# Start-up rework: first x tile through the Vector transpose, W diagonal and id conversion on GpSimd, float32r warm-up matmuls, and reordered loads and first-pair work

A Trainium2 kernel in raw Bass, reviewed for correctness before it was run.

## The reference

~~~python
import numpy as np
import jax
import jax.numpy as jnp
def _softmax(x, axis=-1):
    return jax.nn.softmax(x, axis=axis)
def _gelu(x):
    return jax.nn.gelu(x, approximate=True)
def _silu(x):
    return jax.nn.silu(x)
def _sigmoid(x):
    return jax.nn.sigmoid(x)
def _layernorm(x, axis=-1, eps=1e-05):
    m = jnp.mean(x, axis=axis, keepdims=True)
    v = jnp.var(x, axis=axis, keepdims=True)
    return (x - m) / jnp.sqrt(v + eps)
def _scatter_add(tgt, idx, src, axis=0):
    return tgt.at[idx].add(src)
def _segment_sum(src, seg, n):
    return jax.ops.segment_sum(src, seg, n)
kernel_name = 'mk_cond_resid_d2_seqx_r8_f5f0dd'
def setup_inputs(seed: int=0):
    np.random.seed(seed)
    _w = jnp.asarray
    def _rec_inputs():
        import jax
        import jax.numpy as jnp
        _rk = jax.random.key(seed)
        x = -7.109e-05 + 0.9999 * jax.random.normal(jax.random.fold_in(_rk, 1), (64, 32, 512), jnp.float32)
        _lenS = 32 - jax.random.randint(jax.random.fold_in(_rk, 7), (64,), 0, max(1, 32 // 4) + 1, jnp.int32)
        _lenS2 = 32 - jax.random.randint(jax.random.fold_in(_rk, 8), (64,), 0, max(1, 32 // 4) + 1, jnp.int32)
        itok_B_0_15 = jax.random.randint(jax.random.fold_in(_rk, 11), (64,), 0, 16, jnp.int32)
        itok_B_0_2 = jax.random.randint(jax.random.fold_in(_rk, 12), (64,), 0, 3, jnp.int32)
        return (x, itok_B_0_15, itok_B_0_2)
    x, itok_B_0_15, itok_B_0_2 = _rec_inputs()
    def _L0_cond_setup():
        import jax, jax.numpy as jnp
        import numpy as np
        NUM_CONDITIONS = 16
        IN_CH = 32
        OUT_CH = 32
        B = 64
        T = 512
        key = jax.random.key(seed)
        k_x, k_w, k_c = jax.random.split(key, 3)
        x = jax.random.normal(k_x, (B, IN_CH, T), dtype=jnp.float32)
        bound = float(np.sqrt(6.0 / IN_CH))
        weights = jax.random.uniform(k_w, (NUM_CONDITIONS, IN_CH, OUT_CH), dtype=jnp.float32, minval=-bound, maxval=bound)
        condition = jax.random.randint(k_c, (B,), 0, NUM_CONDITIONS, dtype=jnp.int64)
        return {'x': x, 'weights': weights, 'condition': condition}
    _L0_cond_all = _L0_cond_setup()
    _L0_cond_in = {k: v for k, v in _L0_cond_all.items() if k in ('weights',)}
    del _L0_cond_all
    def _L1_cond_setup():
        import jax, jax.numpy as jnp
        import numpy as np
        B, S, D_IN, D_OUT = (4, 256, 512, 512)
        R, NUM_LABELERS = (32, 5)
        LORA_SCALING = 16 / 32
        key = jax.random.key(seed)
        k1, k2, k3, k4, k5 = jax.random.split(key, 5)
        x = jax.random.normal(k1, (B, S, D_IN), dtype=jnp.float32)
        labeler_index = jax.random.randint(k2, (B,), 0, NUM_LABELERS, dtype=jnp.int64)
        W = jax.random.normal(k3, (D_OUT, D_IN), dtype=jnp.float32) * 0.02
        lora_A = jax.random.normal(k4, (NUM_LABELERS, D_IN, R), dtype=jnp.float32) * 0.02
        lora_B_w = jax.random.normal(k5, (D_OUT, R), dtype=jnp.float32) * 0.02
        return {'x': x, 'labeler_index': labeler_index, 'W': W, 'lora_A': lora_A, 'lora_B_w': lora_B_w}
    _L1_cond_all = _L1_cond_setup()
    _L1_cond_in = {k: v for k, v in _L1_cond_all.items() if k in ('W', 'lora_A', 'lora_B_w')}
    del _L1_cond_all
    return {'x': x, 'itok_B_0_15': itok_B_0_15, 'itok_B_0_2': itok_B_0_2, 'L0_cond_weights': _L0_cond_in['weights'], 'L1_cond_W': _L1_cond_in['W'], 'L1_cond_lora_A': _L1_cond_in['lora_A'], 'L1_cond_lora_B_w': _L1_cond_in['lora_B_w']}
def reference(x, itok_B_0_15, itok_B_0_2, L0_cond_weights, L1_cond_W, L1_cond_lora_A, L1_cond_lora_B_w):
    import jax
    import jax.numpy as jnp
    def _L0_cond_ref(x, weights, condition):
        import jax, jax.numpy as jnp
        import numpy as np
        NUM_CONDITIONS = 16
        IN_CH = 32
        OUT_CH = 32
        B = 64
        T = 512
        W = weights[condition]
        return jnp.einsum('bct,bcd->bdt', x, W)
    def _L1_cond_ref(x, labeler_index, W, lora_A, lora_B_w):
        import jax, jax.numpy as jnp
        import numpy as np
        B, S, D_IN, D_OUT = (4, 256, 512, 512)
        R, NUM_LABELERS = (32, 5)
        LORA_SCALING = 16 / 32
        base = jnp.einsum('bsi,oi->bso', x, W)
        labelers_A = lora_A[labeler_index]
        low = jnp.einsum('bsi,bir->bsr', x, labelers_A)
        delta = jnp.einsum('bsr,or->bso', low, lora_B_w) * LORA_SCALING
        return base + delta
    x = x + _L0_cond_ref(x, L0_cond_weights, itok_B_0_15)
    x = x + _L1_cond_ref(x, itok_B_0_2, L1_cond_W, L1_cond_lora_A, L1_cond_lora_B_w)
    return x
_drawn_inputs = setup_inputs
def setup_inputs(seed=0):
    import zlib
    import numpy as np
    out = dict(_drawn_inputs(seed))
    spreads = {}
    factors = {}
    for name, (base, spread) in spreads.items():
        noise = np.random.default_rng([zlib.crc32(name.encode()), seed]).standard_normal(out[name].shape)
        drawn = base * np.exp(spread * noise) if base else spread * noise
        out[name] = jnp.asarray(drawn.astype(out[name].dtype))
    for name, factor in factors.items():
        out[name] = (out[name] * factor).astype(out[name].dtype)
    return out
~~~

## The kernel before

This version passed the check below.

~~~python
from contextlib import ExitStack
import concourse.bass as bass
from concourse import mybir
F32 = mybir.dt.float32
F32R = mybir.dt.float32r
I32 = mybir.dt.int32
ALU = mybir.AluOpType
COPY = mybir.ActivationFunctionType.Copy
P = 128
def conditioned_lora_kernel(nc, x, cond, label, W0, W, A, Bw, out):
    B, S, T = x.shape
    NL, _, R = A.shape
    O = W.shape[0]
    BT = P // S
    TILES = B // BT
    PAIRS = TILES // 2
    C = T // P
    OC = O // P
    Q = P // R
    ROWS = 2 * P
    WARM = 7
    H = O // 2
    W_ORDER = (1, 0, 3, 2)
    LOOPS = PAIRS // 2 - 1
    assert S == R == 32 and NL == Q + 1 and T == O == 512
    J = T // Q
    assert J == P and C == J // R and C == Q
    x_pair = x.rearrange("(k b) s (q j) -> k q s b j", b=2 * BT, q=Q)
    x_tile = x.rearrange("(k b) s t -> k (b s) t", b=BT)
    A_cols = A.rearrange("l (p c) r -> p l (c r)", c=C)
    out_pair = out.rearrange("(k u b) s t -> k (b s) u t", u=2, b=BT)
    out_tile = out.rearrange("(k b) s t -> k (b s) t", b=BT)
    W0_rows = W0.rearrange("n c d -> (n c) d")
    with ExitStack() as ctx:
        def sb(name, shape, dt=F32):
            return ctx.enter_context(nc.sbuf_tensor(name, shape, dt))
        def ps(name, shape):
            return ctx.enter_context(nc.psum_tensor(name, shape, F32))
        def sem(name):
            return ctx.enter_context(nc.semaphore(name))
        warm = sb("warm", [P, P])
        ident = sb("ident", [P, P])
        fold_id = sb("fold_id", [P, R])
        fold_parts = sb("fold_parts", [P, 2, 2, 2, R])
        fold_to = sb("fold_to", [P, 2, 2, 2, R], F32R)
        block = sb("block", [P, BT])
        p_num = sb("p_num", [P, 1])
        group = sb("group", [P, 1])
        row_of = sb("row_of", [P, 1])
        ids_i = sb("ids_i", [1, 2, B], I32)
        ids_r = sb("ids_r", [1, 2, B], F32R)
        ones_r = sb("ones_r", [1, P], F32R)
        ids_all = sb("ids_all", [P, 2, B])
        w0_row = sb("w0_row", [P, TILES], I32)
        keep = sb("keep", [P, B])
        w_sb = sb("w_sb", [P, OC, T])
        a_sb = sb("a_sb", [P, NL, C, R])
        bw_sb = sb("bw_sb", [P, OC, R])
        a_rep = sb("a_rep", [P, C, 2, 2, R], F32R)
        bw_rep = sb("bw_rep", [P, OC, 2, 2, R], F32R)
        a_stack = sb("a_stack", [P, T], F32R)
        b_stack = sb("b_stack", [P, O], F32R)
        a_diff = sb("a_diff", [P, C, Q, R])
        ad_hi = sb("ad_hi", [P, C, Q, R], F32R)
        ad_lo = sb("ad_lo", [P, C, Q, R], F32R)
        m_hi = sb("m_hi", [P, C, O], F32R)
        m_lo = sb("m_lo", [P, C, O], F32R)
        w0_sel = sb("w0_sel", [P, TILES, S])
        x_rows = sb("x_rows", [P, 2, T])
        x_sb = sb("x_sb", [P, 2, 2, BT, J])
        xt = sb("xt", [P, 2, C, P])
        xt_hi = sb("xt_hi", [P, 2, C, ROWS], F32R)
        xt_lo = sb("xt_lo", [P, 2, C, ROWS], F32R)
        mix = sb("mix", [P, 2, 2, S])
        diag = sb("diag", [P, 2, 2, BT, S])
        diag_hi = sb("diag_hi", [P, 2, 2, BT, S], F32R)
        diag_lo = sb("diag_lo", [P, 2, 2, BT, S], F32R)
        u_hi = sb("u_hi", [P, 2, O], F32R)
        u_lo = sb("u_lo", [P, 2, O], F32R)
        kept = sb("kept", [P, ROWS])
        kept_hi = sb("kept_hi", [P, ROWS], F32R)
        kept_lo = sb("kept_lo", [P, ROWS], F32R)
        low_stack = sb("low_stack", [P, ROWS], F32R)
        y_sb = sb("y_sb", [P, TILES, O])
        p_u = [ps(f"p_u{i}", [P, O]) for i in range(4)]
        p_y = [ps(f"p_y{i}", [P, O]) for i in range(2)]
        p_low = ps("p_low", [P, O])
        p_fold = ps("p_fold", [P, O])
        s_cond_in = sem("s_cond_in")
        s_label_in = sem("s_label_in")
        s_bw_in = sem("s_bw_in")
        s_a0_in = sem("s_a0_in")
        s_a_in = sem("s_a_in")
        s_w_in = [sem(f"s_w_in{i}") for i in range(OC)]
        s_rows_in = [sem(f"s_rows_in{i}") for i in range(2)]
        s_x_in = [sem(f"s_x_in{i}") for i in range(2)]
        s_w0_in = [sem(f"s_w0_in{i}") for i in range(2)]
        s_y_out = sem("s_y_out")
        s_warm = sem("s_warm")
        s_pool = sem("s_pool")
        s_dve = sem("s_dve")
        s_group = sem("s_group")
        s_ids = sem("s_ids")
        s_ids_all = sem("s_ids_all")
        s_ids_sb = sem("s_ids_sb")
        s_keep = sem("s_keep")
        s_row_of = sem("s_row_of")
        s_w0_row = sem("s_w0_row")
        s_diag = sem("s_diag")
        s_diag_right = sem("s_diag_right")
        s_adiff = sem("s_adiff")
        s_adhi = sem("s_adhi")
        s_adlo = sem("s_adlo")
        s_rep = sem("s_rep")
        s_bT = sem("s_bT")
        s_aT = sem("s_aT")
        s_b_stack = sem("s_b_stack")
        s_a_stack = sem("s_a_stack")
        s_rows_t = sem("s_rows_t")
        s_m = sem("s_m")
        s_mhi = sem("s_mhi")
        s_mlo = sem("s_mlo")
        s_xt = sem("s_xt")
        s_xhi = sem("s_xhi")
        s_xlo = sem("s_xlo")
        s_diag32 = sem("s_diag32")
        s_diaghi = sem("s_diaghi")
        s_diaglo = sem("s_diaglo")
        s_low = sem("s_low")
        s_kept = sem("s_kept")
        s_kepthi = sem("s_kepthi")
        s_keptlo = sem("s_keptlo")
        s_fold = sem("s_fold")
        s_stack = sem("s_stack")
        s_u = sem("s_u")
        s_uhi = sem("s_uhi")
        s_ulo = sem("s_ulo")
        s_y = sem("s_y")
        s_y_copied = sem("s_y_copied")
        s_last = sem("s_last")
        left, right = slice(0, H), slice(H, O)
        halves = (left, right)
        blk = ctx.enter_context(nc.Block())
        @blk.sync
        def _(sp):
            def load(p, slot):
                for q in range(Q):
                    sp.dma_start(x_sb[R * q:R * (q + 1), slot].rearrange("s u b j -> s (u b) j"),
                                 x_pair[p, q]).then_inc(s_x_in[slot], 16)
            def store(p):
                sp.wait_ge(s_y_copied, 2 * p + 2)
                sp.dma_start(out_pair[p], y_sb[:, bass.ds(2 * p, 2)]).then_inc(s_y_out, 16)
            sp.dma_start(bw_sb[:], Bw.rearrange("(o p) r -> p o r", p=P)).then_inc(s_bw_in, 16)
            sp.dma_start(w_sb[:, 0], W[0:P, :]).then_inc(s_w_in[0], 16)
            sp.dma_start(x_rows[:, 0], x_tile[0]).then_inc(s_rows_in[0], 16)
            sp.dma_start(ids_i[:, 0], cond.unsqueeze(0)).then_inc(s_cond_in, 16)
            sp.dma_start(ids_i[:, 1], label.unsqueeze(0)).then_inc(s_label_in, 16)
            sp.dma_start(w_sb[:, 2], W[2 * P:3 * P, :]).then_inc(s_w_in[2], 16)
            sp.dma_start(x_rows[:, 1], x_tile[1]).then_inc(s_rows_in[1], 16)
            sp.dma_start(a_sb[:, 1:NL].rearrange("p l c r -> p l (c r)"), A_cols[:, 1:NL]).then_inc(s_a_in, 16)
            load(1, 1)
            load(2, 0)
            with sp.Fori(0, LOOPS - 1) as g:
                for slot in (1, 0):
                    sp.wait_ge(s_xt, 2 * (2 * g + 2 - slot))
                    load(2 * g + 4 - slot, slot)
                    store(2 * g + 1 - slot)
            sp.wait_ge(s_xt, 2 * (PAIRS - 3))
            load(PAIRS - 1, 1)
            store(PAIRS - 4)
            store(PAIRS - 3)
            store(PAIRS - 2)
            sp.wait_ge(s_y_copied, TILES - 1)
            sp.dma_start(out_tile[TILES - 2], y_sb[:, TILES - 2]).then_inc(s_y_out, 16)
            sp.wait_ge(s_last, 2)
            sp.dma_start(out_tile[TILES - 1], y_sb[:, TILES - 1]).then_inc(s_y_out, 16)
            sp.wait_ge(s_y_out, 16 * (PAIRS + 1))
        @blk.gpsimd
        def _(pool):
            nc.gpsimd.iota(p_num[:], pattern=[[0, 1]], base=0, channel_multiplier=1,
                           allow_small_or_imprecise_dtypes=True).then_inc(s_pool, 1)
            pool.wait_ge(s_pool, 1)
            nc.gpsimd.memset(ident[:], 0.0).then_inc(s_pool, 1)
            pool.wait_ge(s_pool, 2)
            nc.gpsimd.affine_select(out=ident[:], in_=ident[:], compare_op=ALU.not_equal, fill=1.0, base=0,
                                    pattern=[[-1, P]], channel_multiplier=1).then_inc(s_pool, 1)
            pool.wait_ge(s_pool, 3)
            nc.gpsimd.memset(fold_id[:], 0.0).then_inc(s_pool, 1)
            for j in range(Q):
                pool.wait_ge(s_pool, 4 + j)
                nc.gpsimd.affine_select(out=fold_id[:], in_=fold_id[:], compare_op=ALU.not_equal, fill=1.0,
                                        base=-R * j, pattern=[[-1, R]], channel_multiplier=1).then_inc(s_pool, 1)
            for o in W_ORDER[2:]:
                pool.wait_ge(s_w_in[o], 16)
                w_diag = w_sb[:, o, P * o:P * (o + 1)]
                nc.gpsimd.tensor_tensor(w_diag, w_diag, ident[:], ALU.add).then_inc(s_diag_right, 1)
            def gather(t):
                nc.gpsimd.indirect_dma_start(
                    out=w0_sel[:, t, :], out_offset=None, in_=W0_rows,
                    in_offset=bass.IndirectOffsetOnAxis(ap=w0_row[:, t:t + 1], axis=0),
                ).then_inc(s_w0_in[t // 2 % 2], 16)
            pool.wait_ge(s_group, BT)
            pool.wait_ge(s_row_of, 1)
            pool.wait_ge(s_ids_sb, 1)
            cond_v = ids_all[:, 0].rearrange("p (k b) -> p b k", b=BT)
            pool.wait_ge(s_diag_right, 2)
            for j in range(BT):
                quad = slice(R * j, R * (j + 1))
                if j:
                    pool.wait_ge(s_w0_row, j)
                nc.gpsimd.tensor_scalar(w0_row[quad], cond_v[quad, j], float(S), row_of[quad, 0:1],
                                        ALU.mult, ALU.add).then_inc(s_w0_row, 1)
            pool.wait_ge(s_w0_row, BT)
            nc.gpsimd.tensor_scalar(keep[:], ids_all[:, 1], -1.0, group[:, 0:1], ALU.add,
                                    ALU.is_equal).then_inc(s_keep, 1)
            pool.wait_ge(s_keep, 1)
            pool.wait_ge(s_a0_in, 16)
            pool.wait_ge(s_a_in, 16)
            nc.gpsimd.tensor_tensor(a_diff[:], a_sb[:, 1:NL].rearrange("p l c r -> p c l r"),
                                    a_sb[:, 0].unsqueeze(2).broadcast_to([P, C, Q, R]),
                                    ALU.subtract).then_inc(s_adiff, 1)
            pool.wait_ge(s_w0_row, BT)
            gather(0)
            gather(1)
            pool.wait_ge(s_adiff, 1)
            pool.wait_ge(s_adhi, 1)
            nc.gpsimd.tensor_tensor(ad_lo[:], a_diff[:], ad_hi[:].bitcast(F32), ALU.subtract).then_inc(s_adlo, 1)
            for p in range(1, PAIRS):
                if p >= 2:
                    pool.wait_ge(s_diag32, p - 1)
                gather(2 * p)
                gather(2 * p + 1)
        @blk.scalar
        def _(act):
            act.dma_start(a_sb[:, 0].rearrange("p c r -> p (c r)"), A_cols[:, 0]).then_inc(s_a0_in, 16)
            act.dma_start(w_sb[:, 1], W[P:2 * P, :]).then_inc(s_w_in[1], 16)
            act.dma_start(w_sb[:, 3], W[3 * P:4 * P, :]).then_inc(s_w_in[3], 16)
            def split_rows(u, bank):
                act.wait_ge(s_rows_t, u + 1)
                nc.scalar.activation(xt_hi[:, 0, :, P * u:P * (u + 1)],
                                     bank[:].rearrange("p (c r) -> p c r", c=C), COPY).then_inc(s_xhi, 1)
            def split_x(t, slot, u):
                act.wait_ge(s_xt, t - 1)
                nc.scalar.activation(xt_hi[:, slot, :, P * u:P * (u + 1)], xt[:, u], COPY).then_inc(s_xhi, 1)
            def split_u(n, u, bank, cols=slice(0, O)):
                act.wait_ge(s_u, n + 1)
                nc.scalar.activation(u_hi[:, u, cols], bank[:, cols], COPY).then_inc(s_uhi, 1)
            def copy_y(t, bank):
                act.wait_ge(s_y, t + 1)
                nc.scalar.activation(y_sb[:, bass.ds(t, 1)], bank[:].unsqueeze(1), COPY).then_inc(s_y_copied, 1)
            def split_m(half, b):
                act.wait_ge(s_m, 2 * half + b + 1)
                nc.scalar.activation(m_hi[:, 2 * b:2 * b + 2, halves[half]],
                                     p_u[2 * half + b][:].rearrange("p (c o) -> p c o", c=2), COPY).then_inc(s_mhi, 1)
            act.wait_ge(s_bT, 1)
            nc.scalar.activation(b_stack[:], p_y[0][:], COPY, scale=0.5).then_inc(s_b_stack, 1)
            act.wait_ge(s_aT, 1)
            nc.scalar.activation(a_stack[:], p_y[1][:], COPY).then_inc(s_a_stack, 1)
            split_rows(0, p_low)
            split_m(0, 0)
            split_m(0, 1)
            split_rows(1, p_fold)
            split_m(1, 0)
            split_m(1, 1)
            act.wait_ge(s_adiff, 1)
            nc.scalar.activation(ad_hi[:], a_diff[:], COPY).then_inc(s_adhi, 1)
            def hi_kept(p):
                act.wait_ge(s_kept, p + 1)
                nc.scalar.activation(kept_hi[:], kept[:], COPY).then_inc(s_kepthi, 1)
            def stack_low(p):
                act.wait_ge(s_fold, p + 1)
                nc.scalar.activation(low_stack[:], p_fold[:, 0:ROWS], COPY).then_inc(s_stack, 1)
            def hi_diag(p, slot):
                act.wait_ge(s_diag32, p + 1)
                nc.scalar.activation(diag_hi[:, slot], diag[:, slot], COPY).then_inc(s_diaghi, 1)
            split_x(2, 1, 0)
            split_x(3, 1, 1)
            hi_diag(0, 0)
            hi_kept(0)
            stack_low(0)
            hi_kept(1)
            split_x(4, 0, 0)
            split_u(0, 0, p_y[0])
            split_u(1, 1, p_y[1])
            stack_low(1)
            hi_diag(1, 1)
            split_x(5, 0, 1)
            copy_y(0, p_u[0])
            copy_y(1, p_u[1])
            split_u(2, 0, p_u[2])
            split_u(3, 1, p_u[3])
            def pair(p, slot, last=False):
                hi_kept(p)
                copy_y(2 * p - 2, p_y[0])
                if not last:
                    split_x(2 * p + 2, 1 - slot, 0)
                copy_y(2 * p - 1, p_y[1])
                stack_low(p)
                if not last:
                    split_x(2 * p + 3, 1 - slot, 1)
                hi_diag(p, slot)
                if not last:
                    split_u(2 * p, 0, p_u[2 * slot])
                    split_u(2 * p + 1, 1, p_u[2 * slot + 1])
            with act.Fori(0, LOOPS - 1) as g:
                for slot in (0, 1):
                    pair(2 * g + 2 + slot, slot)
            pair(PAIRS - 2, 0)
            pair(PAIRS - 1, 1, last=True)
            split_u(TILES - 2, 1, p_u[3], left)
            split_u(TILES - 1, 0, p_u[2])
            split_u(TILES, 1, p_u[0], right)
            copy_y(TILES - 2, p_y[0])
        @blk.vector
        def _(dve):
            def transpose_x(slot, u):
                nc.vector.transpose(xt[:, u].rearrange("p c (b s) -> p c b s", s=S),
                                    x_sb[:, slot, u].rearrange("p b (i c) -> p c b i", c=C)).then_inc(s_xt, 1)
            def split_rows(u, bank):
                dve.wait_ge(s_xhi, u + 1)
                cols = slice(P * u, P * (u + 1))
                nc.vector.tensor_tensor(xt_lo[:, 0, :, cols], bank[:].rearrange("p (c r) -> p c r", c=C),
                                        xt_hi[:, 0, :, cols].bitcast(F32), ALU.subtract).then_inc(s_xlo, 1)
            def split_x(t, slot, u):
                dve.wait_ge(s_xhi, t + 1)
                cols = slice(P * u, P * (u + 1))
                nc.vector.tensor_tensor(xt_lo[:, slot, :, cols], xt[:, u], xt_hi[:, slot, :, cols].bitcast(F32),
                                        ALU.subtract).then_inc(s_xlo, 1)
            def split_u(n, u, bank, cols=slice(0, O)):
                dve.wait_ge(s_uhi, n + 1)
                nc.vector.tensor_tensor(u_lo[:, u, cols], bank[:, cols], u_hi[:, u, cols].bitcast(F32),
                                        ALU.subtract).then_inc(s_ulo, 1)
            def keep_low(p):
                dve.wait_ge(s_low, p + 1)
                labels = keep[:, bass.ds(2 * BT * p, 2 * BT)].unsqueeze(2).broadcast_to([P, 2 * BT, S])
                nc.vector.tensor_tensor(kept[:].rearrange("p (b s) -> p b s", s=S),
                                        p_low[:, 0:ROWS].rearrange("p (b s) -> p b s", s=S),
                                        labels, ALU.mult).then_inc(s_kept, 1)
            def split_low(p):
                dve.wait_ge(s_kepthi, p + 1)
                nc.vector.tensor_tensor(kept_lo[:], kept[:], kept_hi[:].bitcast(F32),
                                        ALU.subtract).then_inc(s_keptlo, 1)
            nc.vector.memset(warm[:], 1.0).then_inc(s_warm, 1)
            for j in range(BT):
                nc.vector.memset(group[R * j:R * (j + 1)], float(j)).then_inc(s_group, 1)
            nc.vector.memset(block[:], 0.0).then_inc(s_group, 1)
            nc.vector.memset(fold_parts[:], 0.0).then_inc(s_group, 1)
            dve.wait_ge(s_group, BT + 2)
            for j in range(BT):
                nc.vector.memset(block[R * j:R * (j + 1), j:j + 1], 1.0).then_inc(s_group, 1)
            dve.wait_ge(s_pool, 1)
            nc.vector.scalar_tensor_tensor(row_of[:], group[:], -float(R), p_num[:], ALU.mult,
                                           ALU.add).then_inc(s_row_of, 1)
            nc.vector.tensor_copy(ones_r[:], warm[0:1, :]).then_inc(s_ids, 1)
            dve.wait_ge(s_bw_in, 16)
            bw_two = bw_sb[:].unsqueeze(2).broadcast_to([P, OC, 2, R])
            nc.vector.tensor_copy(bw_rep[:, :, 0], bw_two).then_inc(s_rep, 1)
            dve.wait_ge(s_rep, 1)
            nc.vector.tensor_tensor(bw_rep[:, :, 1], bw_two, bw_rep[:, :, 0].bitcast(F32),
                                    ALU.subtract).then_inc(s_rep, 1)
            dve.wait_ge(s_a0_in, 16)
            a_two = a_sb[:, 0].unsqueeze(2).broadcast_to([P, C, 2, R])
            nc.vector.tensor_copy(a_rep[:, :, :, 0], a_two).then_inc(s_rep, 1)
            dve.wait_ge(s_rep, 3)
            nc.vector.tensor_tensor(a_rep[:, :, :, 1], a_two, a_rep[:, :, :, 0].bitcast(F32),
                                    ALU.subtract).then_inc(s_rep, 1)
            dve.wait_ge(s_pool, 3)
            for o in W_ORDER[:2]:
                dve.wait_ge(s_w_in[o], 16)
                w_diag = w_sb[:, o, P * o:P * (o + 1)]
                nc.vector.tensor_tensor(w_diag, w_diag, ident[:], ALU.add).then_inc(s_diag, 1)
            dve.wait_ge(s_pool, 4 + Q)
            for part in range(2):
                nc.vector.tensor_copy(fold_parts[:, part, :, part],
                                      fold_id[:].unsqueeze(1).broadcast_to([P, 2, R])).then_inc(s_group, 1)
            dve.wait_ge(s_group, 2 * BT + 4)
            nc.vector.tensor_copy(fold_to[:], fold_parts[:]).then_inc(s_group, 1)
            dve.wait_ge(s_cond_in, 16)
            dve.wait_ge(s_label_in, 16)
            nc.vector.tensor_copy(ids_r[:], ids_i[:]).then_inc(s_ids, 1)
            dve.wait_ge(s_ids_all, 1)
            nc.vector.tensor_copy(ids_all[:].rearrange("p u b -> p (u b)"), p_fold[:, 0:2 * B]).then_inc(s_ids_sb, 1)
            def split_m(half, b):
                dve.wait_ge(s_mhi, 2 * half + b + 1)
                two, cols = slice(2 * b, 2 * b + 2), halves[half]
                nc.vector.tensor_tensor(m_lo[:, two, cols], p_u[2 * half + b][:].rearrange("p (c o) -> p c o", c=2),
                                        m_hi[:, two, cols].bitcast(F32), ALU.subtract).then_inc(s_mlo, 1)
            split_rows(0, p_low)
            split_m(0, 0)
            split_m(0, 1)
            split_rows(1, p_fold)
            split_m(1, 0)
            split_m(1, 1)
            def spread(p, slot, used):
                dve.wait_ge(s_w0_in[slot], 32 * used)
                nc.vector.tensor_tensor(mix[:, slot], w0_sel[:, bass.ds(2 * p, 2)],
                                        fold_id[:].unsqueeze(1).broadcast_to([P, 2, S]), ALU.add).then_inc(s_dve, 1)
                dve.wait_ge(s_dve, p + 1)
                nc.vector.tensor_tensor(diag[:, slot], mix[:, slot].unsqueeze(2).broadcast_to([P, 2, BT, S]),
                                        block[:].unsqueeze(1).unsqueeze(3).broadcast_to([P, 2, BT, S]),
                                        ALU.mult).then_inc(s_diag32, 1)
            def split_diag(p, slot):
                dve.wait_ge(s_diaghi, p + 1)
                nc.vector.tensor_tensor(diag_lo[:, slot], diag[:, slot], diag_hi[:, slot].bitcast(F32),
                                        ALU.subtract).then_inc(s_diaglo, 1)
            dve.wait_ge(s_x_in[1], 16 * Q)
            transpose_x(1, 0)
            transpose_x(1, 1)
            split_x(2, 1, 0)
            split_x(3, 1, 1)
            spread(0, 0, used=1)
            dve.wait_ge(s_keep, 1)
            keep_low(0)
            split_low(0)
            split_diag(0, 0)
            dve.wait_ge(s_keptlo, 1)
            keep_low(1)
            split_low(1)
            dve.wait_ge(s_x_in[0], 16 * Q)
            transpose_x(0, 0)
            transpose_x(0, 1)
            split_x(4, 0, 0)
            split_u(0, 0, p_y[0])
            split_u(1, 1, p_y[1])
            spread(1, 1, used=1)
            split_x(5, 0, 1)
            split_diag(1, 1)
            split_u(2, 0, p_u[2])
            split_u(3, 1, p_u[3])
            def pair(p, slot, used, landed, last=False):
                keep_low(p)
                if not last:
                    dve.wait_ge(s_x_in[1 - slot], 16 * Q * landed)
                    transpose_x(1 - slot, 0)
                split_low(p)
                if not last:
                    transpose_x(1 - slot, 1)
                    split_x(2 * p + 2, 1 - slot, 0)
                spread(p, slot, used)
                if not last:
                    split_x(2 * p + 3, 1 - slot, 1)
                split_diag(p, slot)
                if not last:
                    split_u(2 * p, 0, p_u[2 * slot])
                    split_u(2 * p + 1, 1, p_u[2 * slot + 1])
            with dve.Fori(0, LOOPS - 1) as g:
                for slot in (0, 1):
                    pair(2 * g + 2 + slot, slot, used=g + 2, landed=g + 2)
            pair(PAIRS - 2, 0, used=PAIRS // 2, landed=PAIRS // 2)
            pair(PAIRS - 1, 1, used=PAIRS // 2, landed=None, last=True)
            split_u(TILES - 2, 1, p_u[3], left)
            split_u(TILES - 1, 0, p_u[2])
            split_u(TILES, 1, p_u[0], right)
            for i, (bank, cols) in enumerate(((p_y[1], left), (p_u[1], right))):
                dve.wait_ge(s_y, TILES + i)
                nc.vector.tensor_copy(y_sb[:, TILES - 1, cols], bank[:, cols]).then_inc(s_last, 1)
        @blk.tensor
        def _(pe):
            mm = nc.tensor.matmul
            def low_pair(slot, waits=False):
                for c in range(C):
                    mm(p_low[:, 0:ROWS], ad_hi[:, c], xt_hi[:, slot, c], start=(c == 0), stop=False)
                    mm(p_low[:, 0:ROWS], ad_hi[:, c], xt_lo[:, slot, c], start=False, stop=False)
                if waits:
                    pe.wait_ge(s_adlo, 1)
                for c in range(C):
                    last = mm(p_low[:, 0:ROWS], ad_lo[:, c], xt_hi[:, slot, c], start=False, stop=(c == C - 1))
                last.then_inc(s_low, 1)
            def main_tile(bank, slot, u, cols=slice(0, O), half=None):
                to = bank[:, cols]
                rows = slice(P * u, P * (u + 1))
                for c in range(C):
                    if half is not None:
                        pe.wait_ge(s_mlo, 2 * half + c // 2 + 1)
                    mm(to, xt_hi[:, slot, c, rows], m_hi[:, c, cols], start=(c == 0 and half != 1), stop=False)
                    mm(to, xt_hi[:, slot, c, rows], m_lo[:, c, cols], start=False, stop=False)
                    mm(to, xt_lo[:, slot, c, rows], m_hi[:, c, cols], start=False, stop=False)
            def fold_pair():
                mm(p_fold[:, 0:ROWS], fold_to[:, 0], kept_hi[:], start=True, stop=False)
                mm(p_fold[:, 0:ROWS], fold_to[:, 1], kept_lo[:], start=False, stop=True).then_inc(s_fold, 1)
            def delta_tile(bank, u, cols=slice(0, O)):
                mm(bank[:, cols], low_stack[:, P * u:P * (u + 1)], b_stack[:, cols],
                   start=False, stop=True).then_inc(s_u, 1)
            def mix_tile(n, slot, u, to, cols=slice(0, O)):
                pe.wait_ge(s_uhi, n + 1)
                mm(to[:, cols], diag_hi[:, slot, u], u_hi[:, u, cols], start=True, stop=False)
                mm(to[:, cols], diag_lo[:, slot, u], u_hi[:, u, cols], start=False, stop=False)
                pe.wait_ge(s_ulo, n + 1)
                mm(to[:, cols], diag_hi[:, slot, u], u_lo[:, u, cols], start=False, stop=True).then_inc(s_y, 1)
            def transpose_w(k):
                half, o = k // 2, W_ORDER[k]
                rows_t = w_sb[:, o].rearrange("p (t c) -> p c t", c=C)
                for c in range(C):
                    at = H * (c % 2) + P * (o % 2)
                    mm(p_u[2 * half + c // 2][:, at:at + P], rows_t[:, c], ident[:],
                       start=(k % 2 == 0 and c % 2 == 0), stop=False, is_transpose=True)
            def lora_half(half):
                for c in range(C):
                    last = mm(p_u[2 * half + c // 2][:, H * (c % 2):H * (c % 2 + 1)], a_stack[:, P * c:P * (c + 1)],
                              b_stack[:, halves[half]], start=False, stop=(c % 2 == 1))
                    if c % 2 == 1:
                        last.then_inc(s_m, 1)
            def transpose_rows(u, bank):
                pe.wait_ge(s_rows_in[u], 16)
                rows_t = x_rows[:, u].rearrange("p (t c) -> p c t", c=C)
                for c in range(C):
                    last = mm(bank[:, P * c:P * (c + 1)], rows_t[:, c], ident[:], start=(c == 0), stop=(c == C - 1),
                              is_transpose=True)
                last.then_inc(s_rows_t, 1)
            pe.wait_ge(s_warm, 1)
            for i in range(WARM):
                mm(p_low[:, 0:P], warm[:], warm[:], start=True, stop=True)
            def transpose_groups(bank, source):
                for c in range(C):
                    last = mm(bank[:, P * c:P * (c + 1)], source[:, c].bitcast(F32), ident[:], start=(c == 0),
                              stop=(c == C - 1), is_transpose=True)
                return last
            def spread_ids():
                pe.wait_ge(s_ids, 2)
                mm(p_fold[:, 0:2 * B], ones_r[:], ids_r[:].rearrange("p u b -> p (u b)"), start=True,
                   stop=True).then_inc(s_ids_all, 1)
            pe.wait_ge(s_pool, 3)
            pe.wait_ge(s_rep, 2)
            transpose_groups(p_y[0], bw_rep).then_inc(s_bT, 1)
            pe.wait_ge(s_rep, 4)
            transpose_groups(p_y[1], a_rep).then_inc(s_aT, 1)
            pe.wait_ge(s_diag, 1)
            transpose_w(0)
            pe.wait_ge(s_diag, 2)
            transpose_w(1)
            transpose_rows(0, p_low)
            spread_ids()
            pe.wait_ge(s_b_stack, 1)
            pe.wait_ge(s_a_stack, 1)
            lora_half(0)
            pe.wait_ge(s_diag_right, 1)
            transpose_w(2)
            pe.wait_ge(s_diag_right, 2)
            transpose_w(3)
            lora_half(1)
            pe.wait_ge(s_ids_sb, 1)
            transpose_rows(1, p_fold)
            pe.wait_ge(s_xlo, 1)
            main_tile(p_y[0], 0, 0, left, half=0)
            pe.wait_ge(s_xlo, 2)
            main_tile(p_y[1], 0, 1, left, half=0)
            main_tile(p_y[0], 0, 0, right, half=1)
            pe.wait_ge(s_adhi, 1)
            low_pair(0, waits=True)
            main_tile(p_y[1], 0, 1, right, half=1)
            pe.wait_ge(s_xlo, 4)
            pe.wait_ge(s_kept, 1)
            low_pair(1)
            pe.wait_ge(s_keptlo, 1)
            fold_pair()
            main_tile(p_u[2], 1, 0)
            pe.wait_ge(s_stack, 1)
            delta_tile(p_y[0], 0)
            delta_tile(p_y[1], 1)
            pe.wait_ge(s_keptlo, 2)
            fold_pair()
            main_tile(p_u[3], 1, 1)
            pe.wait_ge(s_diaglo, 1)
            mix_tile(0, 0, 0, p_u[0])
            mix_tile(1, 0, 1, p_u[1])
            pe.wait_ge(s_stack, 2)
            delta_tile(p_u[2], 0)
            delta_tile(p_u[3], 1)
            def pair(p, slot, last=False):
                pe.wait_ge(s_xlo, 2 * p + 2)
                low_pair(slot)
                pe.wait_ge(s_diaglo, p)
                pe.wait_ge(s_y_copied, 2 * p - 3)
                mix_tile(2 * p - 2, 1 - slot, 0, p_y[0])
                main_tile(p_u[2 * slot], slot, 0)
                pe.wait_ge(s_y_copied, 2 * p - 2)
                mix_tile(2 * p - 1, 1 - slot, 1, p_y[1])
                pe.wait_ge(s_keptlo, p + 1)
                fold_pair()
                if not last:
                    main_tile(p_u[2 * slot + 1], slot, 1)
                    pe.wait_ge(s_stack, p + 1)
                    delta_tile(p_u[2 * slot], 0)
                    delta_tile(p_u[2 * slot + 1], 1)
            with pe.Fori(0, LOOPS - 1) as g:
                for slot in (0, 1):
                    pair(2 * g + 2 + slot, slot)
            pair(PAIRS - 2, 0)
            pair(PAIRS - 1, 1, last=True)
            main_tile(p_u[3], 1, 1, left)
            pe.wait_ge(s_stack, PAIRS)
            delta_tile(p_u[3], 1, left)
            delta_tile(p_u[2], 0)
            main_tile(p_u[0], 1, 1, right)
            delta_tile(p_u[0], 1, right)
            pe.wait_ge(s_diaglo, PAIRS)
            pe.wait_ge(s_y_copied, TILES - 2)
            mix_tile(TILES - 1, 1, 0, p_y[0])
            mix_tile(TILES - 2, 1, 1, p_y[1], left)
            mix_tile(TILES, 1, 1, p_u[1], right)
_INS = ["x", "itok_B_0_15", "itok_B_0_2", "L0_cond_weights", "L1_cond_W", "L1_cond_lora_A", "L1_cond_lora_B_w"]
def kernel(**inputs):
    import numpy as np
    import concourse.bacc as bacc
    from concourse.bass_utils import run_bass_kernel_spmd
    nc = bacc.Bacc("TRN2", target_bir_lowering=False, num_devices=1)
    arrays, args = {}, []
    for name in _INS:
        a = np.ascontiguousarray(inputs[name])
        arrays[f"in_{name}"] = a
        args.append(nc.dram_tensor(f"in_{name}", a.shape, mybir.dt.from_np(a.dtype), kind="ExternalInput").ap())
    shape = inputs["x"].shape
    out = nc.dram_tensor("out_0", shape, F32, kind="ExternalOutput").ap()
    conditioned_lora_kernel(nc, *args, out)
    r = run_bass_kernel_spmd(nc, [arrays], core_ids=[0])
    return r.results[0]["out_0"]
~~~

## The change

The change shortens the prologue. Tile 0 of x is loaded straight into the `x_sb` layout and transposed on the Vector engine, so TensorE transposes only one tile through `p_fold`, and `p_low` is left to the warm-up. All four identity additions into W and the id conversion now run on GpSimd, and the loads are redistributed between the SP and ACT queues. The warm-up becomes six 512-column float32r matmuls, and the first pair's label masking runs ahead of its mix-matrix work so the fold can start sooner.

~~~diff
--- before.py
+++ after.py
@@ -17,9 +17,9 @@
     C = T // P
     OC = O // P
     Q = P // R
     ROWS = 2 * P
-    WARM = 7
+    WARM = 6
     H = O // 2
     W_ORDER = (1, 0, 3, 2)
     LOOPS = PAIRS // 2 - 1
     assert S == R == 32 and NL == Q + 1 and T == O == 512
@@ -37,9 +37,9 @@
         def ps(name, shape):
             return ctx.enter_context(nc.psum_tensor(name, shape, F32))
         def sem(name):
             return ctx.enter_context(nc.semaphore(name))
-        warm = sb("warm", [P, P])
+        warm = sb("warm", [P, P], F32R)
         ident = sb("ident", [P, P])
         fold_id = sb("fold_id", [P, R])
         fold_parts = sb("fold_parts", [P, 2, 2, 2, R])
         fold_to = sb("fold_to", [P, 2, 2, 2, R], F32R)
@@ -65,9 +65,9 @@
         ad_lo = sb("ad_lo", [P, C, Q, R], F32R)
         m_hi = sb("m_hi", [P, C, O], F32R)
         m_lo = sb("m_lo", [P, C, O], F32R)
         w0_sel = sb("w0_sel", [P, TILES, S])
-        x_rows = sb("x_rows", [P, 2, T])
+        x_rows = sb("x_rows", [P, T])
         x_sb = sb("x_sb", [P, 2, 2, BT, J])
         xt = sb("xt", [P, 2, C, P])
         xt_hi = sb("xt_hi", [P, 2, C, ROWS], F32R)
         xt_lo = sb("xt_lo", [P, 2, C, ROWS], F32R)
@@ -91,9 +91,10 @@
         s_bw_in = sem("s_bw_in")
         s_a0_in = sem("s_a0_in")
         s_a_in = sem("s_a_in")
         s_w_in = [sem(f"s_w_in{i}") for i in range(OC)]
-        s_rows_in = [sem(f"s_rows_in{i}") for i in range(2)]
+        s_first_in = sem("s_first_in")
+        s_rows_in = sem("s_rows_in")
         s_x_in = [sem(f"s_x_in{i}") for i in range(2)]
         s_w0_in = [sem(f"s_w0_in{i}") for i in range(2)]
         s_y_out = sem("s_y_out")
         s_warm = sem("s_warm")
@@ -106,9 +107,9 @@
         s_keep = sem("s_keep")
         s_row_of = sem("s_row_of")
         s_w0_row = sem("s_w0_row")
         s_diag = sem("s_diag")
-        s_diag_right = sem("s_diag_right")
+        s_first_t = sem("s_first_t")
         s_adiff = sem("s_adiff")
         s_adhi = sem("s_adhi")
         s_adlo = sem("s_adlo")
         s_rep = sem("s_rep")
@@ -150,16 +151,16 @@
             def store(p):
                 sp.wait_ge(s_y_copied, 2 * p + 2)
                 sp.dma_start(out_pair[p], y_sb[:, bass.ds(2 * p, 2)]).then_inc(s_y_out, 16)
             sp.dma_start(bw_sb[:], Bw.rearrange("(o p) r -> p o r", p=P)).then_inc(s_bw_in, 16)
-            sp.dma_start(w_sb[:, 0], W[0:P, :]).then_inc(s_w_in[0], 16)
-            sp.dma_start(x_rows[:, 0], x_tile[0]).then_inc(s_rows_in[0], 16)
-            sp.dma_start(ids_i[:, 0], cond.unsqueeze(0)).then_inc(s_cond_in, 16)
-            sp.dma_start(ids_i[:, 1], label.unsqueeze(0)).then_inc(s_label_in, 16)
-            sp.dma_start(w_sb[:, 2], W[2 * P:3 * P, :]).then_inc(s_w_in[2], 16)
-            sp.dma_start(x_rows[:, 1], x_tile[1]).then_inc(s_rows_in[1], 16)
+            for q in range(Q):
+                sp.dma_start(x_sb[R * q:R * (q + 1), 0, 0], x_pair[0, q, :, 0:BT]).then_inc(s_first_in, 16)
+            for o in W_ORDER[2:]:
+                sp.dma_start(w_sb[:, o], W[P * o:P * (o + 1), :]).then_inc(s_w_in[o], 16)
+            sp.dma_start(x_rows[:], x_tile[1]).then_inc(s_rows_in, 16)
             sp.dma_start(a_sb[:, 1:NL].rearrange("p l c r -> p l (c r)"), A_cols[:, 1:NL]).then_inc(s_a_in, 16)
             load(1, 1)
+            sp.wait_ge(s_first_t, 1)
             load(2, 0)
             with sp.Fori(0, LOOPS - 1) as g:
                 for slot in (1, 0):
                     sp.wait_ge(s_xt, 2 * (2 * g + 2 - slot))
@@ -189,12 +190,15 @@
             for j in range(Q):
                 pool.wait_ge(s_pool, 4 + j)
                 nc.gpsimd.affine_select(out=fold_id[:], in_=fold_id[:], compare_op=ALU.not_equal, fill=1.0,
                                         base=-R * j, pattern=[[-1, R]], channel_multiplier=1).then_inc(s_pool, 1)
-            for o in W_ORDER[2:]:
+            pool.wait_ge(s_cond_in, 16)
+            pool.wait_ge(s_label_in, 16)
+            nc.gpsimd.tensor_copy(ids_r[:], ids_i[:]).then_inc(s_ids, 1)
+            for o in W_ORDER:
                 pool.wait_ge(s_w_in[o], 16)
                 w_diag = w_sb[:, o, P * o:P * (o + 1)]
-                nc.gpsimd.tensor_tensor(w_diag, w_diag, ident[:], ALU.add).then_inc(s_diag_right, 1)
+                nc.gpsimd.tensor_tensor(w_diag, w_diag, ident[:], ALU.add).then_inc(s_diag, 1)
             def gather(t):
                 nc.gpsimd.indirect_dma_start(
                     out=w0_sel[:, t, :], out_offset=None, in_=W0_rows,
                     in_offset=bass.IndirectOffsetOnAxis(ap=w0_row[:, t:t + 1], axis=0),
@@ -202,9 +206,9 @@
             pool.wait_ge(s_group, BT)
             pool.wait_ge(s_row_of, 1)
             pool.wait_ge(s_ids_sb, 1)
             cond_v = ids_all[:, 0].rearrange("p (k b) -> p b k", b=BT)
-            pool.wait_ge(s_diag_right, 2)
+            pool.wait_ge(s_diag, 4)
             for j in range(BT):
                 quad = slice(R * j, R * (j + 1))
                 if j:
                     pool.wait_ge(s_w0_row, j)
@@ -218,28 +222,33 @@
             pool.wait_ge(s_a_in, 16)
             nc.gpsimd.tensor_tensor(a_diff[:], a_sb[:, 1:NL].rearrange("p l c r -> p c l r"),
                                     a_sb[:, 0].unsqueeze(2).broadcast_to([P, C, Q, R]),
                                     ALU.subtract).then_inc(s_adiff, 1)
+            pool.wait_ge(s_adiff, 1)
+            pool.wait_ge(s_adhi, 1)
+            nc.gpsimd.tensor_tensor(ad_lo[:], a_diff[:], ad_hi[:].bitcast(F32), ALU.subtract).then_inc(s_adlo, 1)
             pool.wait_ge(s_w0_row, BT)
             gather(0)
             gather(1)
-            pool.wait_ge(s_adiff, 1)
-            pool.wait_ge(s_adhi, 1)
-            nc.gpsimd.tensor_tensor(ad_lo[:], a_diff[:], ad_hi[:].bitcast(F32), ALU.subtract).then_inc(s_adlo, 1)
             for p in range(1, PAIRS):
                 if p >= 2:
                     pool.wait_ge(s_diag32, p - 1)
                 gather(2 * p)
                 gather(2 * p + 1)
         @blk.scalar
         def _(act):
             act.dma_start(a_sb[:, 0].rearrange("p c r -> p (c r)"), A_cols[:, 0]).then_inc(s_a0_in, 16)
-            act.dma_start(w_sb[:, 1], W[P:2 * P, :]).then_inc(s_w_in[1], 16)
-            act.dma_start(w_sb[:, 3], W[3 * P:4 * P, :]).then_inc(s_w_in[3], 16)
-            def split_rows(u, bank):
-                act.wait_ge(s_rows_t, u + 1)
-                nc.scalar.activation(xt_hi[:, 0, :, P * u:P * (u + 1)],
-                                     bank[:].rearrange("p (c r) -> p c r", c=C), COPY).then_inc(s_xhi, 1)
+            for o in W_ORDER[:2]:
+                act.dma_start(w_sb[:, o], W[P * o:P * (o + 1), :]).then_inc(s_w_in[o], 16)
+            act.dma_start(ids_i[:, 0], cond.unsqueeze(0)).then_inc(s_cond_in, 16)
+            act.dma_start(ids_i[:, 1], label.unsqueeze(0)).then_inc(s_label_in, 16)
+            def split_first():
+                act.wait_ge(s_first_t, 1)
+                nc.scalar.activation(xt_hi[:, 0, :, 0:P], xt[:, 0], COPY).then_inc(s_xhi, 1)
+            def split_rows():
+                act.wait_ge(s_rows_t, 1)
+                nc.scalar.activation(xt_hi[:, 0, :, P:ROWS],
+                                     p_fold[:].rearrange("p (c r) -> p c r", c=C), COPY).then_inc(s_xhi, 1)
             def split_x(t, slot, u):
                 act.wait_ge(s_xt, t - 1)
                 nc.scalar.activation(xt_hi[:, slot, :, P * u:P * (u + 1)], xt[:, u], COPY).then_inc(s_xhi, 1)
             def split_u(n, u, bank, cols=slice(0, O)):
@@ -255,12 +264,12 @@
             act.wait_ge(s_bT, 1)
             nc.scalar.activation(b_stack[:], p_y[0][:], COPY, scale=0.5).then_inc(s_b_stack, 1)
             act.wait_ge(s_aT, 1)
             nc.scalar.activation(a_stack[:], p_y[1][:], COPY).then_inc(s_a_stack, 1)
-            split_rows(0, p_low)
+            split_first()
             split_m(0, 0)
             split_m(0, 1)
-            split_rows(1, p_fold)
+            split_rows()
             split_m(1, 0)
             split_m(1, 1)
             act.wait_ge(s_adiff, 1)
             nc.scalar.activation(ad_hi[:], a_diff[:], COPY).then_inc(s_adhi, 1)
@@ -274,10 +283,10 @@
                 act.wait_ge(s_diag32, p + 1)
                 nc.scalar.activation(diag_hi[:, slot], diag[:, slot], COPY).then_inc(s_diaghi, 1)
             split_x(2, 1, 0)
             split_x(3, 1, 1)
+            hi_kept(0)
             hi_diag(0, 0)
-            hi_kept(0)
             stack_low(0)
             hi_kept(1)
             split_x(4, 0, 0)
             split_u(0, 0, p_y[0])
@@ -315,13 +324,16 @@
         def _(dve):
             def transpose_x(slot, u):
                 nc.vector.transpose(xt[:, u].rearrange("p c (b s) -> p c b s", s=S),
                                     x_sb[:, slot, u].rearrange("p b (i c) -> p c b i", c=C)).then_inc(s_xt, 1)
-            def split_rows(u, bank):
-                dve.wait_ge(s_xhi, u + 1)
-                cols = slice(P * u, P * (u + 1))
-                nc.vector.tensor_tensor(xt_lo[:, 0, :, cols], bank[:].rearrange("p (c r) -> p c r", c=C),
-                                        xt_hi[:, 0, :, cols].bitcast(F32), ALU.subtract).then_inc(s_xlo, 1)
+            def split_first():
+                dve.wait_ge(s_xhi, 1)
+                nc.vector.tensor_tensor(xt_lo[:, 0, :, 0:P], xt[:, 0], xt_hi[:, 0, :, 0:P].bitcast(F32),
+                                        ALU.subtract).then_inc(s_xlo, 1)
+            def split_rows():
+                dve.wait_ge(s_xhi, 2)
+                nc.vector.tensor_tensor(xt_lo[:, 0, :, P:ROWS], p_fold[:].rearrange("p (c r) -> p c r", c=C),
+                                        xt_hi[:, 0, :, P:ROWS].bitcast(F32), ALU.subtract).then_inc(s_xlo, 1)
             def split_x(t, slot, u):
                 dve.wait_ge(s_xhi, t + 1)
                 cols = slice(P * u, P * (u + 1))
                 nc.vector.tensor_tensor(xt_lo[:, slot, :, cols], xt[:, u], xt_hi[:, slot, :, cols].bitcast(F32),
@@ -339,9 +351,9 @@
             def split_low(p):
                 dve.wait_ge(s_kepthi, p + 1)
                 nc.vector.tensor_tensor(kept_lo[:], kept[:], kept_hi[:].bitcast(F32),
                                         ALU.subtract).then_inc(s_keptlo, 1)
-            nc.vector.memset(warm[:], 1.0).then_inc(s_warm, 1)
+            nc.vector.memset(warm[:].bitcast(F32), 1.0).then_inc(s_warm, 1)
             for j in range(BT):
                 nc.vector.memset(group[R * j:R * (j + 1)], float(j)).then_inc(s_group, 1)
             nc.vector.memset(block[:], 0.0).then_inc(s_group, 1)
             nc.vector.memset(fold_parts[:], 0.0).then_inc(s_group, 1)
@@ -350,9 +362,9 @@
                 nc.vector.memset(block[R * j:R * (j + 1), j:j + 1], 1.0).then_inc(s_group, 1)
             dve.wait_ge(s_pool, 1)
             nc.vector.scalar_tensor_tensor(row_of[:], group[:], -float(R), p_num[:], ALU.mult,
                                            ALU.add).then_inc(s_row_of, 1)
-            nc.vector.tensor_copy(ones_r[:], warm[0:1, :]).then_inc(s_ids, 1)
+            nc.vector.tensor_copy(ones_r[:], warm[0:1, :].bitcast(F32)).then_inc(s_ids, 1)
             dve.wait_ge(s_bw_in, 16)
             bw_two = bw_sb[:].unsqueeze(2).broadcast_to([P, OC, 2, R])
             nc.vector.tensor_copy(bw_rep[:, :, 0], bw_two).then_inc(s_rep, 1)
             dve.wait_ge(s_rep, 1)
@@ -363,33 +375,28 @@
             nc.vector.tensor_copy(a_rep[:, :, :, 0], a_two).then_inc(s_rep, 1)
             dve.wait_ge(s_rep, 3)
             nc.vector.tensor_tensor(a_rep[:, :, :, 1], a_two, a_rep[:, :, :, 0].bitcast(F32),
                                     ALU.subtract).then_inc(s_rep, 1)
-            dve.wait_ge(s_pool, 3)
-            for o in W_ORDER[:2]:
-                dve.wait_ge(s_w_in[o], 16)
-                w_diag = w_sb[:, o, P * o:P * (o + 1)]
-                nc.vector.tensor_tensor(w_diag, w_diag, ident[:], ALU.add).then_inc(s_diag, 1)
+            dve.wait_ge(s_first_in, 16 * Q)
+            nc.vector.transpose(xt[:, 0].rearrange("p c (b s) -> p c b s", s=S),
+                                x_sb[:, 0, 0].rearrange("p b (i c) -> p c b i", c=C)).then_inc(s_first_t, 1)
             dve.wait_ge(s_pool, 4 + Q)
             for part in range(2):
                 nc.vector.tensor_copy(fold_parts[:, part, :, part],
                                       fold_id[:].unsqueeze(1).broadcast_to([P, 2, R])).then_inc(s_group, 1)
             dve.wait_ge(s_group, 2 * BT + 4)
             nc.vector.tensor_copy(fold_to[:], fold_parts[:]).then_inc(s_group, 1)
-            dve.wait_ge(s_cond_in, 16)
-            dve.wait_ge(s_label_in, 16)
-            nc.vector.tensor_copy(ids_r[:], ids_i[:]).then_inc(s_ids, 1)
             dve.wait_ge(s_ids_all, 1)
             nc.vector.tensor_copy(ids_all[:].rearrange("p u b -> p (u b)"), p_fold[:, 0:2 * B]).then_inc(s_ids_sb, 1)
+            split_first()
             def split_m(half, b):
                 dve.wait_ge(s_mhi, 2 * half + b + 1)
                 two, cols = slice(2 * b, 2 * b + 2), halves[half]
                 nc.vector.tensor_tensor(m_lo[:, two, cols], p_u[2 * half + b][:].rearrange("p (c o) -> p c o", c=2),
                                         m_hi[:, two, cols].bitcast(F32), ALU.subtract).then_inc(s_mlo, 1)
-            split_rows(0, p_low)
             split_m(0, 0)
             split_m(0, 1)
-            split_rows(1, p_fold)
+            split_rows()
             split_m(1, 0)
             split_m(1, 1)
             def spread(p, slot, used):
                 dve.wait_ge(s_w0_in[slot], 32 * used)
@@ -403,16 +410,17 @@
                 dve.wait_ge(s_diaghi, p + 1)
                 nc.vector.tensor_tensor(diag_lo[:, slot], diag[:, slot], diag_hi[:, slot].bitcast(F32),
                                         ALU.subtract).then_inc(s_diaglo, 1)
             dve.wait_ge(s_x_in[1], 16 * Q)
+            dve.wait_ge(s_xlo, 1)
             transpose_x(1, 0)
             transpose_x(1, 1)
             split_x(2, 1, 0)
             split_x(3, 1, 1)
-            spread(0, 0, used=1)
             dve.wait_ge(s_keep, 1)
             keep_low(0)
             split_low(0)
+            spread(0, 0, used=1)
             split_diag(0, 0)
             dve.wait_ge(s_keptlo, 1)
             keep_low(1)
             split_low(1)
@@ -499,18 +507,11 @@
                     last = mm(p_u[2 * half + c // 2][:, H * (c % 2):H * (c % 2 + 1)], a_stack[:, P * c:P * (c + 1)],
                               b_stack[:, halves[half]], start=False, stop=(c % 2 == 1))
                     if c % 2 == 1:
                         last.then_inc(s_m, 1)
-            def transpose_rows(u, bank):
-                pe.wait_ge(s_rows_in[u], 16)
-                rows_t = x_rows[:, u].rearrange("p (t c) -> p c t", c=C)
-                for c in range(C):
-                    last = mm(bank[:, P * c:P * (c + 1)], rows_t[:, c], ident[:], start=(c == 0), stop=(c == C - 1),
-                              is_transpose=True)
-                last.then_inc(s_rows_t, 1)
             pe.wait_ge(s_warm, 1)
             for i in range(WARM):
-                mm(p_low[:, 0:P], warm[:], warm[:], start=True, stop=True)
+                mm(p_low[:], warm[:], warm[:].unsqueeze(1).broadcast_to([P, 4, P]), start=True, stop=True)
             def transpose_groups(bank, source):
                 for c in range(C):
                     last = mm(bank[:, P * c:P * (c + 1)], source[:, c].bitcast(F32), ident[:], start=(c == 0),
                               stop=(c == C - 1), is_transpose=True)
@@ -527,20 +528,24 @@
             pe.wait_ge(s_diag, 1)
             transpose_w(0)
             pe.wait_ge(s_diag, 2)
             transpose_w(1)
-            transpose_rows(0, p_low)
             spread_ids()
             pe.wait_ge(s_b_stack, 1)
             pe.wait_ge(s_a_stack, 1)
             lora_half(0)
-            pe.wait_ge(s_diag_right, 1)
+            pe.wait_ge(s_diag, 3)
             transpose_w(2)
-            pe.wait_ge(s_diag_right, 2)
+            pe.wait_ge(s_diag, 4)
             transpose_w(3)
+            pe.wait_ge(s_ids_sb, 1)
+            pe.wait_ge(s_rows_in, 16)
+            rows_t = x_rows[:].rearrange("p (t c) -> p c t", c=C)
+            for c in range(C):
+                last = mm(p_fold[:, P * c:P * (c + 1)], rows_t[:, c], ident[:], start=(c == 0), stop=(c == C - 1),
+                          is_transpose=True)
+            last.then_inc(s_rows_t, 1)
             lora_half(1)
-            pe.wait_ge(s_ids_sb, 1)
-            transpose_rows(1, p_fold)
             pe.wait_ge(s_xlo, 1)
             main_tile(p_y[0], 0, 0, left, half=0)
             pe.wait_ge(s_xlo, 2)
             main_tile(p_y[1], 0, 1, left, half=0)
~~~

## The check

The check is the build for the chip, then a run in the instruction-level simulator with its race detector on. The run must end, and the outputs must be finite and agree with the reference within bounds. The ways it can end:

A. it passes
B. a data race: two accesses to the same memory (SBUF, PSUM or DRAM) that nothing orders, a PSUM bank conflict among them
C. a semaphore race: a wait that different increments can meet, or an increment or clear that is not ordered with a wait and can change what the wait sees
D. deadlock or hang: instructions wait on each other for ever, whether the build finds the cycle, the simulator stops, or the run times out
E. NaN or inf turns up in an output or on the way
F. wrong values: finite, but they differ from the reference by more than the check allows
G. a read of memory that was never written or still holds another tile's data, or an access out of bounds
H. the build refuses the kernel: no space, an operand or instruction that the hardware rules do not allow, or a check of the builder such as low-precision accumulation
I. the chip stops the program with an error

## The review, before the run

**Tile 0 and `x_sb` slot 0.** Four DMAs add 64 to `s_first_in`, and DVE waits `16 * Q` = 64. `load(2, 0)` overwrites the slot only after `sp.wait_ge(s_first_t, 1)`, so the transpose has read it. `s_x_in[0]` stays untouched until that load, so its later counts hold. `s_xt` is not incremented by the first transpose, so `split_x`'s `t - 1` and the SP loop's waits remain right.

**Layout.** The Vector transpose puts element `q*128 + 4*i + c` on partition `32*q + i`, that is `t = 4*partition + c`. The PE path, `"p (t c) -> p c t"`, gives the same order for tile 1, and W uses it too.

**`xt[:, 0]` reuse.** ACT's `split_first` waits `s_first_t`, and DVE's waits `s_xhi` 1. Before `transpose_x(1, 0)` overwrites it, ACT's read is covered by that `s_xhi` wait. DVE's own read is covered by the new `dve.wait_ge(s_xlo, 1)`. `s_xhi` and `s_xlo` still reach 2 before tile 2.

**`p_fold`.** `spread_ids` writes it and DVE copies it out under `s_ids_all`. PE waits `s_ids_sb` before the tile-1 transposes. ACT reads after `s_rows_t`, and DVE after `s_xhi` 2, so the two readers never overlap. The first `fold_pair` comes after `s_xlo` 4. The transposes sit between `transpose_w(3)` and `lora_half(1)` but use another bank, so the start flag cannot clear the sums in `p_u[2]` or `p_u[3]`.

**`p_low`.** Only the warm-up touches it before `low_pair(0)`, which opens with `start=True`.

**W and `s_diag`.** GpSimd alone makes four increments in `W_ORDER`, and PE waits 1, 2, 3, 4 before the matching `transpose_w(k)`. `ident` is complete by the `s_pool` waits that precede this.

**`s_ids`.** DVE (`ones_r`) and GpSimd (`ids_r`) each add one, unordered. The only wait is for 2, the total, so neither alone can meet it. The ids are small integers, exact after conversion.

**Deadlock.**
- GpSimd needs only loads until `s_group`, `s_row_of` and `s_ids_sb`.
- DVE reaches `s_ids_sb` through PE's `spread_ids`, which precedes PE's waits on `s_b_stack` and `s_a_stack`.
- `ad_lo` now precedes the gathers and waits ACT's `ad_hi`. That needs PE's `lora_half(1)` and the `split_m` calls, none of which needs a gather.

**First pair.** ACT runs `hi_kept(0)`, `hi_diag(0, 0)`, `stack_low(0)`. DVE runs `keep_low(0)`, `split_low(0)`, `spread(0, 0)`, `split_diag(0, 0)`. These orders agree. `s_fold` 1 needs only `s_keptlo` 1. `hi_kept(1)` follows `stack_low(0)`, so `kept_hi` has been read. `kept` is overwritten only after `s_kepthi` 1 and `s_keptlo` 1.

**Loops.** Their bodies are unchanged, and the counts entering them are the same.

**Least trusted place.** The doubt is the warm-up operand. `nc.vector.memset(warm[:].bitcast(F32), 1.0)` writes float32 bytes that `mm(p_low[:], warm[:], ...)` reads as F32R. Every other F32R tensor is produced by an instruction whose output is F32R. Even the constants take an extra copy, `fold_parts` to `fold_to` and `warm` to `ones_r`. A build rule demanding a rounding producer would refuse this line. Nothing shown establishes such a rule, and 1.0 needs no rounding.

The moving operand is also `[P, 4, P]` against a two-dimensional output of 512 columns. The element counts agree and the output is exactly one bank. Multi-dimensional stationary operands already pass, but this is the first such moving operand.

No ordering fault remains open; the residual risk is in the builder.

A 0.54, B 0.05, C 0.04, D 0.03, E 0.01, F 0.02, G 0.01, H 0.29, I 0.01

Forecast: A

## The result

The version passed the check. It also gave the right result on a Trainium2 chip.

## Which parts matter

Each of these was run through the same check:

- the change without its part at lines 222 to 262 (from `pool.wait_ge(s_w0_row, BT)`) of the kernel before: failed with a data race ("RaceCondition: Single-core race (core 0) / WRITE(w_sb) without proper synchronization with prior op WRITE(w_sb) that updates s_w_in3 to 16, but this WRITE only waited on s_w_in3 >= 0. Both are SDMA packets (numbered per (queue, engine) ring, over the whole run, in the order their producers registered them): prior is packets on HWDGE queue of Activation (qActDynamicHW) engines 0,1,2,3,4,5,6,7,8,9,10,11,12,13,14,15 (#2 on engine 0); current is packets on HWDGE queue of SP (qSPDynamicHW) engines 0,1,2,3,4,5,6,7,8,9,10,11,12,13,14,15 (#5 on engine 0): differ")

## Why

**W chunks.** `W_ORDER` is (1, 0, 3, 2). After the change ACT loads `W_ORDER[:2]`, chunks 1 and 0, and SP loads `W_ORDER[2:]`, chunks 3 and 2. Each chunk is loaded by one DMA, and each `s_w_in[o]` gets 16 from it.

The run with lines 222 to 262 left as they were decides this point. There ACT still issued `act.dma_start(w_sb[:, 3], W[3 * P:4 * P, :])` while SP's new loop also loaded chunk 3. The race detector reported "WRITE(w_sb) without proper synchronization with prior op WRITE(w_sb) that updates s_w_in3 to 16". By the code, that mixture also never loads chunk 0 or the ids, and its old `split_rows(1, p_fold)` waits for an `s_rows_t` of 2 that never comes. The run stopped before showing any of that.

**Tile 0 in `x_sb` slot 0.** Four DMAs raise `s_first_in` to 64, and DVE waits for the full `16 * Q`. SP holds `load(2, 0)` behind `sp.wait_ge(s_first_t, 1)`. Without that wait the load could overwrite the slot before the transpose reads it (not run).

**`xt[:, 0]`.** ACT and DVE both read it in `split_first`, and `transpose_x(1, 0)` later overwrites it. DVE's `dve.wait_ge(s_xhi, 1)` covers ACT's read. The new `dve.wait_ge(s_xlo, 1)` covers DVE's own read; dropping it would leave only same-engine program order (not run). The first transpose raises `s_first_t`, not `s_xt`, so `split_x`'s `t - 1` and SP's loop waits keep their meaning.

**First pair.** ACT's `hi_kept(0)` now precedes `hi_diag(0, 0)`, and DVE's `split_low(0)` now precedes `spread(0, 0)`. DVE's move needs ACT's. With ACT's old order and DVE's new one, `hi_diag(0, 0)` would wait on `s_diag32`. Its producer, DVE's `spread(0, 0)`, would sit behind `split_low(0)`, which waits on `s_kepthi`. That increment comes from `hi_kept(0)`, behind `hi_diag(0, 0)` on ACT, so the cycle would be closed (not run).

**`ad_lo` before the gathers.** GpSimd waits for `s_adhi`, which ACT raises after `split_m(1, 1)`. That chain needs PE's `lora_half(1)`, DVE's `s_ids_sb` copy, GpSimd's own earlier instructions and loads, but no gather, so the new place closes no cycle through the gathers.

**`p_fold` and `p_low`.** PE waits `s_ids_sb` before transposing tile 1 into `p_fold`, so DVE's copy of the ids is finished. The fold comes after `s_xlo` 4, so both readers of tile 1 are done. `p_low` holds only warm-up sums until `low_pair(0)` opens with `start=(c == 0)`.

**`s_ids` and `s_diag`.** Two engines now raise `s_ids`, but its only wait is for the total, 2. A wait for 1 could have been met by either increment. `s_diag` has one producer, four increments in `W_ORDER`, and PE waits 1 to 4 in that order.

**Warm-up.** The build accepted a float32 memset through `warm[:].bitcast(F32)` and the `[P, 4, P]` moving operand. Nothing reads these products, so neither run tests their values.

The evidence does not settle which of the new waits are strictly needed, since only one part was left out in a run and that run stopped on the doubled load. It also gives no timing.

## On a chip

A simulator pass leaves open how the engines interleave on silicon, where the Trainium skill's PSUM page says a bank-and-quadrant collision raises an error and mostly gives wrong data. Here a Trainium2 run also gave the right result, though one run need not meet every interleaving. Whether the prologue became faster is not shown. The warm-up's values stay untested too, because by the code `low_pair(0)` overwrites columns 0 to 255 unread and nothing reads the other columns.

## The review in hindsight

The forecast was right. The deciding steps were the reuse checks on `x_sb` slot 0, `xt[:, 0]` and `p_fold`, together with the matched ACT and DVE orders in the first pair; the passing run agrees with each of them.

There is one real gap. The paragraph "W and `s_diag`" counts GpSimd's increments but never lists which queue loads which chunk. Expanding `W_ORDER[:2]` on ACT and `W_ORDER[2:]` on SP into (1, 0) and (3, 2) would have shown four chunks loaded once each. That is the only place where a run shows that half of a move alone is a race.

The 0.29 on a build refusal rested on the float32 memset into an F32R tile and on the new moving operand. The review said itself that no rule was shown, and the build accepted both. Naming them as the least trusted place was fair.

## What to carry to other kernels

When loads move between queues, expand every loop and slice into a list of chunk, writer and semaphore, and check that each chunk appears exactly once; half of such a move raced here. When a buffer gains an extra early use, find the wait that orders each of its readers before the next write. When work that two engines trade through semaphores is reordered on one, trace the waits across both, since the other's order may have to change too. When several DMAs share one semaphore, check that the wait is for the full total of all increments that can have reached it, since the Trainium skill's DMA page says an intermediate count does not tell which bytes have landed.
